# A change to a kernel

A Trainium2 kernel in raw Bass. Each change is traced through the code before it is run; then its result is given, and at the end why.

## The inputs

The reference program's inputs, by name, type and shape:

~~~text
L0_attn_hidden_states: float32 [2, 1024, 256]
L0_attn_Wqkv_w: float32 [4096, 256]
L0_attn_Wqkv_b: float32 [4096]
L0_attn_lambda_q1: float32 [128]
L0_attn_lambda_k1: float32 [128]
L0_attn_lambda_q2: float32 [128]
L0_attn_lambda_k2: float32 [128]
L0_attn_subln_w: float32 [256]
L0_attn_out_w: float32 [256, 2048]
L0_attn_out_b: float32 [256]
L0_ffn_W1: float32 [1024, 256]
L0_ffn_W2: float32 [256, 1024]
L0_ffn_W3: float32 [1024, 256]
L1_attn_Wq: float32 [256, 256]
L1_attn_bq: float32 [256]
L1_attn_Wk: float32 [256, 256]
L1_attn_bk: float32 [256]
L1_attn_Wv: float32 [256, 256]
L1_attn_bv: float32 [256]
L1_attn_Wo: float32 [256, 256]
L1_attn_bo: float32 [256]
L1_ffn_w12: float32 [8, 256, 256]
L1_ffn_w3: float32 [8, 256, 128]
L1_ffn_router_w: float32 [8, 256]
L1_ffn_expert_bias: float32 [8]
L1_ffn_sw1: float32 [1024, 256]
L1_ffn_sw2: float32 [1024, 256]
L1_ffn_sw3: float32 [256, 1024]
~~~

## The kernel

This version passes the check below. Parts that the changes do not touch are left out, as marked.

~~~python
from contextlib import ExitStack
import numpy as np
import concourse.bass as bass
from concourse import mybir
F32 = mybir.dt.float32
F32R = mybir.dt.float32r
BF16 = mybir.dt.bfloat16
ACT = mybir.ActivationFunctionType
ALU = mybir.AluOpType
AX = mybir.AxisListType
P = 128
B, T, HID = 2, 1024, 256
NT = T // P
KC = HID // P
HALF = 512
# ... lines 16 to 23 left out
UNITS0 = 12
SPLIT_STEPS = (8, 9, 10, 11)
# ... lines 26 to 34 stand in the diff
CH_F0, CH_SHARED, CH_ROUTED = 8, 8, 8
EXPERTS = 8
# ... lines 37 to 42 left out
def program(nc, d, ctx):
    def sem(name):
        return ctx.enter_context(nc.semaphore(name))
    def sb(name, shape, dt=F32, scope=ctx):
        return scope.enter_context(nc.sbuf_tensor(name, shape, dt))
    ps = [ctx.enter_context(nc.psum_tensor(f"ps{i}", [P, 2 * HALF], F32)) for i in range(4)]
    ring = [ps[0][:, 0:HALF], ps[0][:, HALF:], ps[1][:, 0:HALF], ps[1][:, HALF:]]
    xt_bank = [ps[2][:, 0:HALF], ps[2][:, HALF:], ps[3][:, 0:HALF], ps[3][:, HALF:]]
    X = sb("X", [P, NT, HID])
# ... lines 52 to 59 stand in the diff
    bb = sb("bb", [P, 4])
    rsel = sb("rsel", [P, 32])
    rbias = sb("rbias", [P, EXPERTS])
    first = sb("first", [P, EXPERTS])
# ... lines 64 to 73 left out
    with ExitStack() as s:
        mask_raw = sb("mask_raw", [P, P], F32, s)
# ... lines 76 to 85 left out
    with ExitStack() as s:
# ... lines 87 to 96 left out
        with ExitStack() as r:
            ramp = sb("ramp", [HEADS1, T], F32, r)
            ramp_hl = sb("ramp_hl", [HEADS1, 2, T], F32R, r)
            ones = sb("ones", [HEADS1, T], F32, r)
            zeros = sb("zeros", [2, T], F32, r)
        E1 = [sb(f"E1_{i}", [P, T], F32, s) for i in range(2)]
        E2 = [sb(f"E2_{i}", [P, T], F32, s) for i in range(2)]
        PT_h = [sb(f"PT_h{i}", [P, T], F32R, s) for i in range(2)]
        PT_l = [sb(f"PT_l{i}", [P, T], F32R, s) for i in range(2)]
# ... lines 106 to 113 left out
        On = [sb(f"On{i}", [P, 2, E0], F32, s) for i in range(2)]
        OT_h = [sb(f"OT_h{i}", [P, 4, P], F32R, s) for i in range(2)]
# ... lines 116 to 121 stand in the diff
    Wv_l = sb("Wv_l", [P, 2, KC, HID], F32R, s)
    Rw_raw = sb("Rw_raw", [P, KC, P], F32, s)
    Rw_h = sb("Rw_h", [P, KC, P], F32R, s)
    Rw_l = sb("Rw_l", [P, KC, P], F32R, s)
    Fw_raw = [sb(f"Fw_raw{i}", [P, FFN_COLS], F32, s) for i in range(2)]
    Wb_raw = sb("Wb_raw", [P, KC, 4 * P], F32, s)
# ... lines 128 to 137 stand in the diff
        LG = Hf[0]
        sc = sb("sc", [P, NT, EXPERTS], F32, s)
        sel = sb("sel", [P, NT, EXPERTS], F32, s)
        ta = sb("ta", [P, NT, EXPERTS], F32, s)
        tb = sb("tb", [P, NT, EXPERTS], F32, s)
        comb_oh = sb("comb_oh", [P, 2, NT, EXPERTS], F32, s)
        comb, oh = comb_oh[:, 0], comb_oh[:, 1]
        tm = sb("tm", [P, NT], F32, s)
# ... lines 146 to 160 stand in the diff
    w2_in = sem("w2_in")
    x_in = sem("x_in")
# ... lines 163 to 173 left out
    pre_dve = sem("pre_dve")
# ... lines 175 to 243 left out
    filled = sem("filled")
# ... lines 245 to 251 left out
    rows_ready = sem("rows_ready")
    rows_out = sem("rows_out")
# ... lines 254 to 260 stand in the diff
    nm_both = sem("nm_both")
    nm_hi = sem("nm_hi")
    nm_lo = sem("nm_lo")
    nt_ps = sem("nt_ps")
    n_done = sem("n_done")
    t_ready = sem("t_ready")
    t_used = sem("t_used")
    pv1_done = sem("pv1_done")
    ots_done = [sem("ots_done0"), sem("ots_done1")]
# ... lines 270 to 280 left out
    def tile(i, n=P):
# ... lines 282 to 288 stand in the diff
        return ps[2 if alone and t % 2 else 3][:, HALF:]
    def root_cols(a, half):
        return a.rearrange("p (h t) -> p h t", h=2)[:, :, tile(half, NT // 2)]
    def v_bank(t):
        return ps[3 - t % 2][:, HALF:HALF + E0]
# ... lines 294 to 300 left out
    def out0(s, late):
# ... lines 302 to 304 left out
        if not NT <= s < NT + NT // 2:
# ... lines 306 to 325 stand in the diff
                body(q, False)
        else:
            body(0, False)
        body(n - 1, True)
# ... lines 330 to 336 stand in the diff
        return kb, max(half, kb * P), half + HALF
    LN_B = 4 * NT
    UNITS_IT = UNITS0 + NT
# ... lines 340 to 345 stand in the diff
        def load_wa(g):
            sp.dma_start(Wa_raw[:], d["wa"][g]).then_inc(wa_in, 16)
        def load_ba(g):
            sp.dma_start(ba[:], d["ba"][g]).then_inc(ba_in, 16)
# ... lines 350 to 369 stand in the diff
            sp.dma_start(Fw_raw[j % 2][:, 0:2 * KC * P], d["fa"][c]).then_inc(fw_in[j % 2], 16)
# ... lines 371 to 373 left out
        sp.dma_start(w2a[:], d["w2"]).then_inc(w2_in, 16)
# ... lines 375 to 377 left out
        for t, src in ((ident, "ident"), (mask_raw, "mask"), (bb, "bb"), (rsel, "rsel"), (subln, "subln")):
            sp.dma_start(t[:], d[src]).then_inc(const_in, 16)
        for t, src in ((rows_bc, "rows"), (lam_in, "lam"), (rbias, "rbias"), (first, "first")):
            sp.dma_start(t[:], d[src].partition_broadcast(P)).then_inc(const_in, 16)
# ... lines 382 to 386 left out
        for r in range(2):
            sp.dma_start(d["krows"][:, r], ones[:]).then_inc(rows_out, 16)
        sp.dma_start(d["krows"][:, 2:4], ramp_hl[:].bitcast(F32)).then_inc(rows_out, 16)
        sp.dma_start(d["qrows"][0:2], zeros[:]).then_inc(rows_out, 16)
        sp.dma_start(d["qrows"][2:4], ones[0:2]).then_inc(rows_out, 16)
        sp.wait_ge(w2_out, 16)
        sp.wait_ge(rows_out, 80)
        with sp.Fori(0, B) as b:
# ... lines 395 to 407 left out
            sp.dma_start(Wv_raw[:], d["wvo"]).then_inc(wv_in, 16)
            sp.dma_start(Rw_raw[:], d["rw"]).then_inc(rw_in, 16)
            sp.dma_start(Wb_raw[:], d["wb"]).then_inc(wb_in, 16)
# ... lines 411 to 416 left out
            for c in range(2, CH_SHARED):
                if c == QUAD:
# ... lines 419 to 421 left out
                    for e in range(EXPERTS):
                        src = d["combs"].rearrange("(t e) p -> e t p", e=EXPERTS)[e]
                        sp.dma_start(comb_bc[:, e], src.partition_broadcast(P)).then_inc(comb_in, 16)
# ... lines 425 to 429 left out
            for q in range(STORES):
                sp.wait_ge(ln_done, LN_B * b + LN_B - NT + (q + 1) * (NT // STORES))
                t = slice(q * (NT // STORES), (q + 1) * (NT // STORES))
                sp.dma_start(d["out"][b].rearrange("(t p) n -> p t n", p=P)[:, t], X[:, t]).then_inc(out_done, 16)
        sp.wait_ge(out_done, 16 * STORES * B + 1)
    @block.tensor
    def _(pe):
# ... lines 437 to 485 left out
        def attn0_group(b, g, out, last):
# ... lines 487 to 495 left out
            def scores(n):
# ... lines 497 to 501 left out
                for m in range(2):
                    if n >= 1:
                        pe.wait_ge(exp_done[m], STEPS0 * it + n)
# ... lines 505 to 511 stand in the diff
                i = n % NT
                if n < NT:
                    pe.wait_ge(v_lo, NT * it + n + 1)
                pe.wait_ge(pt_lo, STEPS0 * it + n + 1)
                if n >= 1:
                    pe.wait_ge(o_done, STEPS0 * it + n)
                for kb in range(i + 1):
                    mm = pass3(pe, ps[3][:, 0:E0], PT_h[n % 2][:, tile(kb)], PT_l[n % 2][:, tile(kb)], V_h[:, kb, :], V_l[:, kb, :],
                               kb == 0, kb == i)
                mm.then_inc(pv_done, 1)
            def transpose_p(n):
# ... lines 523 to 527 left out
                for kb in range(n % NT + 1):
# ... lines 529 to 620 left out
                mm = pass3(pe, ring[n % 2], Wb_h[:, c, w], Wb_l[:, c, w], XT_h[:, c, x], XT_l[:, c, x], c == 0, c == KC - 1)
            mm.then_inc(u_mm, 1)
# ... lines 623 to 638 stand in the diff
            for i in range(4):
                mm = nc.tensor.transpose(ps[3][:, tile(i)], nmax1_cols[:, 4 * h + i, :].bitcast(F32), ident[:])
# ... lines 641 to 667 stand in the diff
                for half in range(2):
                    pe.wait_ge(ots_done[half], H + 2)
                for t in range(NT):
                    mm = nc.tensor.matmul(ps[3][:, HALF + tile(t, 32).start:HALF + tile(t, 32).stop], OTs[:, tile(t)], rsel[:],
                                          start=True, stop=True)
                mm.then_inc(o_ps, 1)
            for kind, n in slot1(h):
                if kind == "a":
                    score_piece(b, h + 1, n)
                elif kind == "t":
                    score_piece_t(n)
                elif kind == "n":
# ... lines 680 to 690 stand in the diff
                for c in range(KC):
                    for r in range(2):
                        mm = nc.tensor.transpose(xt_bank[j][:, c * 2 * P + r * P:c * 2 * P + (r + 1) * P],
                                                 O1[:, 2 * j + r, tile(c)], ident[:])
# ... lines 695 to 716 left out
        def router_weights(b):
            pe.wait_ge(rt_dve, R_B * b + R_B)
            nc.tensor.transpose(ps[0][:, 0:P], comb_oh[:].rearrange("p a t e -> p (a t e)"), ident[:]).then_inc(ct_ps, 1)
        for h in range(2):
            transpose_x(0, 0, h)
        pe.wait_ge(pre_dve, 8)
# ... lines 723 to 727 left out
        with pe.Fori(0, B) as b:
# ... lines 729 to 732 left out
            pe.wait_ge(pre_dve, 13)
# ... lines 734 to 741 left out
            for kind, n in FIRST1:
# ... lines 743 to 747 left out
                elif kind == "V":
                    values1(b, n)
                elif kind == "a":
                    if n == PIECES1 - 1:
                        pe.wait_ge(o_zero, b + 1)
                        pe.wait_ge(v1_done, NT * b + NT)
# ... lines 754 to 760 stand in the diff
            ffn(b, 1, CH_F0, CH_SHARED + CH_ROUTED)
            for h in range(2):
                transpose_x(b + 1, 0, h)
    @block.scalar
    def _(act):
        def x_parts(b, k, h):
            for j in (2 * h, 2 * h + 1):
                act.wait_ge(xt_ps, LN_B // 2 * b + 4 * k + j + 1)
                nc.scalar.copy(XT_h[:, :, tile(j, 2 * P)], xt_bank[j].rearrange("p (c n) -> p c n", c=KC)).then_inc(xt_hi, 1)
# ... lines 770 to 772 left out
        def split_wa(it, i):
            if i == 0:
                act.wait_ge(wa_in, 16 * it + 16)
                q = slice(2 * D0, UNITS0 // 2 * D0)
# ... lines 777 to 779 left out
            nc.scalar.copy(Wa_h[part], Wa_raw[part]).then_inc(wa_hi, 1)
# ... lines 781 to 784 left out
        def take0(it, u):
            if u < UNITS0:
                act.wait_ge(pj_mm, UNITS_IT * it + u + 1)
                dst = K_h[:, u // 2, tile(u % 2, HALF)] if u < 4 else \
                    Q_h[:, (u - 4) // 4, (u - 4) // 2 % 2, tile(u % 2, HALF)]
                nc.scalar.activation(dst, ring[u % 4], ACT.Identity, bias=ba[:, u // 2:u // 2 + 1]).then_inc(pj_hi, 1)
        def out_root(it, half):
            act.wait_ge(or_var, 2 * it + half + 1)
            nc.scalar.activation(root_cols(orms[:, 1], half), root_cols(orms[:, 0], half), ACT.Sqrt).then_inc(or_act, 1)
        def out_high(it, t, alone=False):
# ... lines 795 to 797 left out
            nc.scalar.copy(OT_h[t % 2][:], out_bank(t, alone).rearrange("p (c n) -> p c n", c=4)).then_inc(ot_hi, 1)
        def attn0_group(b, g, out, last):
# ... lines 800 to 804 left out
            def high(n):
# ... lines 806 to 809 left out
                nc.scalar.copy(PT_h[n % 2][:, 0:w], ps[2][:, 0:w]).then_inc(pt_hi, 1)
            def squares(n):
                act.wait_ge(o_done, STEPS0 * it + n + 1)
                act.wait_ge(sq_done, STEPS0 * it + n + 1)
                nc.scalar.activation(sq_junk[:].unsqueeze(1), O[:, n % NT, bass.ds(g % 2 * 2 + n // NT, 1), :], ACT.Square,
                                     accum_out=ssq[:, bass.ds(g % 2 * STEPS0 + n, 1)]).then_inc(sq_done, 1)
            for s in range(STEPS0):
# ... lines 817 to 821 left out
                for m, e in ((0, E1[s % 2]), (1, E2[s % 2])):
# ... lines 823 to 825 left out
                    nc.scalar.activation(e[:, 0:w], ps[m][:, 0:w], ACT.Exp, bias=nmax[:, s % 4, m:m + 1],
                                         accum_out=lsum[:, s % 4, m:m + 1]).then_inc(exp_done[m], 1)
                for t in v_tiles(s):
                    act.wait_ge(pj_dve, UNITS_IT * it + UNITS0 + t + 1)
                    nc.scalar.copy(V_h[:, t, :], O[:, t, bass.ds(g % 2 * 2 + 1, 1), :]).then_inc(v_hi, 1)
# ... lines 831 to 837 left out
            for kind, n in tail0(last):
# ... lines 839 to 848 left out
                elif kind == "v":
                    if n == STEPS0 - 2:
# ... lines 851 to 853 left out
                        nc.scalar.copy(Wo_h[:], Wo_raw[:]).then_inc(wo_hi, 1)
# ... lines 855 to 865 left out
        def ffn_split(b, c, j):
            cc = b * CHUNKS + c
            act.wait_ge(fw_in[j % 2], b * (CHUNKS * 16) + (c + (2 - j % 2)) * 16)
            nc.scalar.copy(Fw_h[j][:], Fw_raw[j % 2][:]).then_inc(fw_hi, 1)
        def ffn(b, c0, chunks, routed_from):
            def body(q, last, routed=False):
                for j in range(QUAD):
# ... lines 873 to 877 left out
                    for h in range(2):
                        act.wait_ge(gate_mm, 2 * cc + h + 1)
                        act.wait_ge(gu_used, 2 * cc + h + 1)
                        nc.scalar.activation(silu_g[h][:], ps[2 + h][:, 0:HALF], ACT.Silu).then_inc(silu_done, 1)
                        if routed:
                            act.wait_ge(hm_done, 2 * (b * EXPERTS + (c - (CH_F0 + CH_SHARED))) + h + 1)
                        else:
                            act.wait_ge(gu_used, 2 * cc + h + 3)
                        nc.scalar.copy(H_h[j % 2][:, tile(h, HALF)], Hf[j % 2][:, tile(h, HALF)]).then_inc(h_hi, 1)
            if routed_from is None:
                quads(act, chunks // QUAD, body)
            else:
                with act.Fori(0, (routed_from - c0) // QUAD) as q:
                    body(q, False)
                for q in range((routed_from - c0) // QUAD, chunks // QUAD):
                    body(q, q == chunks // QUAD - 1, True)
        def split_wb(it):
            act.wait_ge(wb_in, 16 * it + 16)
            nc.scalar.copy(Wb_h[:], Wb_raw[:]).then_inc(wb_hi, 1)
        def project1(b, n):
            r, h = unit1(n)
            act.wait_ge(u_mm, 8 * b + n + 1)
            nc.scalar.activation(QK_h[:, r, tile(h, HALF)], ring[n % 2], ACT.Identity, bias=bb[:, r:r + 1]).then_inc(u_hi, 1)
# ... lines 901 to 916 stand in the diff
                elif kind == "c" and n == 0:
                    act.wait_ge(pv1_done, 3 * H + 1 + 3)
                    nc.scalar.copy(OTs[:, 0:HALF], ps[2][:, 0:HALF]).then_inc(ots_done[0], 1)
        def attn1_out(b):
            for j in range(NT // 2):
                act.wait_ge(o1t_ps, 4 * b + j + 1)
                nc.scalar.copy(O1T_h[:, :, tile(j, 2 * P)],
                               xt_bank[j].rearrange("p (c n) -> p c n", c=KC)).then_inc(o1t_hi, 1)
        def router(b):
            act.wait_ge(lg_t, b + 1)
            nc.scalar.activation(ta[:], ps[1][:].rearrange("p (t n) -> p t n", t=NT)[:, :, 0:EXPERTS], ACT.Exp,
                                 scale=-1.0).then_inc(sig_exp, 1)
# ... lines 929 to 937 left out
        act.wait_ge(pre_dve, 13)
        nc.scalar.activation(lam_exp[:], lam_sum[:], ACT.Exp).then_inc(pre_act, 1)
        with act.Fori(0, B) as b:
# ... lines 941 to 952 left out
            nc.scalar.copy(Wv_h[:], Wv_raw[:]).then_inc(wv_hi, 1)
# ... lines 954 to 957 left out
            for kind, n in FIRST1:
                if kind == "U":
# ... lines 960 to 966 stand in the diff
            attn1_out(b)
# ... lines 968 to 978 left out
    def _(dve):
# ... lines 980 to 985 left out
        def residual(b, k, t, y):
            nc.vector.tensor_tensor(X[:, t, :], y, X[:, t, :], ALU.add).then_inc(z_done, 1)
        def stats(b, k, t):
            dve.wait_ge(z_done, LN_B * b + NT * k + t + 1)
            nc.vector.bn_stats(st[:, t, :], X[:, t, :]).then_inc(ln_st, 1)
# ... lines 991 to 1018 left out
        def take0(it, u):
            h, l = (K_h, K_l) if u < 4 else (Q_h, Q_l)
            at = (slice(None), u // 2) if u < 4 else (slice(None), (u - 4) // 4, (u - 4) // 2 % 2)
# ... lines 1022 to 1026 left out
        def out_mean(it, g, half):
            dve.wait_ge(sq_done, STEPS0 * it + (STEPS0 if half else STEPS0 - NT // 2) + 1)
            nc.vector.tensor_scalar(root_cols(orms[:, 0], half), root_cols(ssq[:, bass.ds(g % 2 * STEPS0, STEPS0)], half),
                                    1.0 / E0, EPS, ALU.mult, ALU.add).then_inc(or_var, 1)
        def out_rstd(it, half):
            dve.wait_ge(or_act, 2 * it + half + 1)
            nc.vector.reciprocal(root_cols(orstd[:], half), root_cols(orms[:, 1], half)).then_inc(or_done, 1)
            dve.wait_ge(or_done, 2 * it + half + 1)
# ... lines 1035 to 1045 left out
        def attn0_group(b, g, out, last):
            it = b * GROUPS0 + g
            def project_out(s, late):
                for kind, t in out0(s, late) if out else ():
# ... lines 1050 to 1053 left out
                    else:
                        dve.wait_ge(y_mm, NT * (it - 1) + t + 1)
                        nc.vector.tensor_tensor(X[:, t, :], ring[t % 2 * 2 + 1][:, 0:HID], X[:, t, :],
                                                ALU.add).then_inc(y_added, 1)
# ... lines 1058 to 1069 left out
            def output(n):
                dve.wait_ge(pv_done, STEPS0 * it + n + 1)
                nc.vector.tensor_scalar(O[:, n % NT, bass.ds(g % 2 * 2 + n // NT, 1), :],
                                        ps[3][:, 0:E0].unsqueeze(1), rsum[:, n % 8, 0:1], None,
                                        ALU.mult).then_inc(o_done, 1)
            for s in range(STEPS0):
# ... lines 1076 to 1086 left out
                for m in range(2):
                    dve.wait_ge(s_ready[m], STEPS0 * it + s + 1)
                    nc.vector.tensor_reduce(nmax[:, s % 4, m:m + 1], ps[m][:, 0:(s % NT + 1) * P], AX.X, ALU.max,
                                            negate=True).then_inc(nmax_ready[m], 1)
                for t in v_tiles(s):
                    dve.wait_ge(pj_mm, UNITS_IT * it + UNITS0 + t + 1)
                    nc.vector.tensor_tensor(O[:, t, bass.ds(g % 2 * 2 + 1, 1), :], v_bank(t).unsqueeze(1),
                                            bva[:].unsqueeze(1), ALU.add).then_inc(pj_dve, 1)
# ... lines 1095 to 1123 left out
        def ffn(b, layer, c0, chunks, routed):
            if not routed:
# ... lines 1126 to 1128 left out
                nc.vector.memset(ps[1][:], 0.0).then_inc(y_zero, 1)
                if layer == 1:
                    dve.wait_ge(ct_ps, b + 1)
                    nc.vector.tensor_copy(combT[:], ps[0][0:NT * EXPERTS, 0:P]).then_inc(ct_copy, 1)
                    dve.wait_ge(ct_copy, b + 1)
                    nc.vector.memset(ps[0][:, 0:HALF], 0.0).then_inc(y_zero, 1)
            with dve.Fori(0, chunks // QUAD) as q:
                for j in range(QUAD):
                    c = q * QUAD + (c0 + j)
                    cc = b * CHUNKS + c
                    for h in range(2):
# ... lines 1140 to 1145 left out
                        if routed:
                            dve.wait_ge(gu_used, 2 * cc + h + 3)
                            dve.wait_ge(comb_in, EXPERTS * 16 * b + EXPERTS * 16)
                            nc.vector.tensor_tensor(Hf[j % 2][:, n], Hf[j % 2][:, n],
                                                    comb_bc[:, bass.ds(q * QUAD + j, 1), tile(h, 4)]
                                                    .rearrange("p e t n -> p (e t n)"), ALU.mult).then_inc(hm_done, 1)
        def ffn_out(b, k, c_end):
            def bank(t):
# ... lines 1154 to 1157 left out
            add_norm(b, k, bank, lambda t: ring[t // 2][:, tile(t % 2, HID)])
        def project1(b, n):
            r, h = unit1(n)
            dve.wait_ge(u_hi, 8 * b + n + 1)
            nc.vector.scalar_tensor_tensor(out=QK_l[:, r, tile(h, HALF)], in0=ring[n % 2], scalar=bb[:, r:r + 1],
                                           in1=QK_h[:, r, tile(h, HALF)].bitcast(F32), op0=ALU.add,
                                           op1=ALU.subtract).then_inc(u_lo, 1)
        def row_max(H, k):
# ... lines 1166 to 1173 stand in the diff
            tiles = tile(h, 4)
            dve.wait_ge(a_used, PIECES1 * H + k + 3)
            if h == 1:
                nc.vector.tensor_tensor(nmax1[:, tiles], nmax1_part[:, 0], nmax1_part[:, 1], ALU.min).then_inc(nm_both, 1)
                dve.wait_ge(nm_both, H + 1)
            full = nmax1[:, tiles].unsqueeze(2).to_broadcast([P, 4, 2])
            high, low = (nmax1_cols[:, tiles, MAX_ROW + i::SLOT1] for i in range(2))
            nc.vector.tensor_copy(high, full).then_inc(nm_hi, 1)
            dve.wait_ge(nm_hi, 2 * H + h + 1)
            nc.vector.tensor_tensor(low, full, high.bitcast(F32), ALU.subtract).then_inc(nm_lo, 1)
        def attn1_head(b, h):
            H = HEADS1 * b + h
            def output(h):
                H = HEADS1 * b + h
                summed = ps[3][:, HALF:HALF + NT * 32].rearrange("p (t e) -> p t e", t=NT)
                dve.wait_ge(o_ps, H + 1)
                nc.vector.reciprocal(rsum1[:], summed[:, :, D1]).then_inc(rs1_done, 1)
                dve.wait_ge(rs1_done, H + 1)
                nc.vector.tensor_tensor(O1[:, :, tile(h, D1)], summed[:, :, 0:D1],
                                        rsum1[:].unsqueeze(2).to_broadcast([P, NT, D1]), ALU.mult).then_inc(o1_done, 1)
            for kind, n in slot1(h):
# ... lines 1195 to 1206 stand in the diff
                n = tile(j, 2 * P)
                nc.vector.tensor_tensor(O1T_l[:, :, n], xt_bank[j].rearrange("p (c n) -> p c n", c=KC),
# ... lines 1209 to 1212 left out
        def router(b):
            for h in range(2):
                dve.wait_ge(lg_mm, 2 * b + h + 1)
                nc.vector.tensor_copy(LG[:, tile(h, HALF)], ps[0][:, tile(h, HALF)]).then_inc(lg_copy, 1)
            dve.wait_ge(sig_exp, b + 1)
            done = [0]
            def then(ins):
                done[0] += 1
                ins.then_inc(rt_dve, 1)
                dve.wait_ge(rt_dve, R_B * b + done[0])
# ... lines 1223 to 1245 left out
            assert done[0] == R_B
        dve.wait_ge(w2_in, 32)
        src, dst = w2a, w2b
        for n, h in enumerate((1, 2, 4)):
            v, o = (a[:].rearrange("p (g r h) n -> p g r (h n)", r=2, h=h) for a in (src, dst))
            nc.vector.tensor_tensor(o[:, :, 0], v[:, :, 0], v[:, :, 1], ALU.add).then_inc(pre_dve, 1)
            nc.vector.tensor_tensor(o[:, :, 1], v[:, :, 0], v[:, :, 1], ALU.subtract).then_inc(pre_dve, 1)
            dve.wait_ge(pre_dve, 2 + 2 * n)
            src, dst = dst, src
# ... lines 1255 to 1257 left out
        nc.vector.tensor_copy(hada[:], hada_raw[:]).then_inc(pre_dve, 1)
        nc.vector.tensor_copy(w2_h[:], src[:]).then_inc(pre_hi, 1)
        dve.wait_ge(pre_hi, 1)
# ... lines 1261 to 1268 stand in the diff
                                           accum_out=lam_sum[:, k:k + 1]).then_inc(pre_dve, 1)
        nc.vector.tensor_scalar(subln[:], subln[:], 1.0 - LAMBDA_INIT, None, ALU.mult)
        dve.wait_ge(pre_act, 1)
        nc.vector.scalar_tensor_tensor(out=neglam[:], in0=lam_exp[:, 1:2], scalar=-LAMBDA_INIT, in1=lam_exp[:, 0:1],
                                       op0=ALU.add, op1=ALU.subtract).then_inc(pre_dve, 1)
        dve.wait_ge(pre_dve, 14)
# ... lines 1275 to 1280 left out
        with dve.Fori(0, B) as b:
# ... lines 1282 to 1288 left out
            attn0_group(b, GROUPS0 - 1, True, True)
            attn0_out(b)
# ... lines 1291 to 1297 stand in the diff
                        x_parts(b, 2, 1)
                    project1(b, n)
                elif kind == "V":
                    dve.wait_ge(v1_mm, NT * b + n + 1)
                    nc.vector.tensor_tensor(Vs[:, n, :, 0:D1], ring[2 + n % 2][:, 0:HID].rearrange("p (h e) -> p h e", h=HEADS1),
                                            rows_bc[:, 2, :].rearrange("p (h e) -> p h e", h=HEADS1),
                                            ALU.add).then_inc(v1_done, 1)
                    if n == 0:
# ... lines 1306 to 1312 stand in the diff
            router(b)
# ... lines 1314 to 1319 left out
    def _(pool):
        def low(dst, full, high):
            return nc.gpsimd.tensor_tensor(dst, full, high.bitcast(F32), ALU.subtract)
        def split_wa(it, i):
            pool.wait_ge(wa_hi, 4 * it + i + 1)
            part = (slice(None), i // 2, tile(i % 2, PROJ0 // 2))
            low(Wa_l[part], Wa_raw[part], Wa_h[part]).then_inc(wa_lo, 1)
        def attn0_group(b, g, last):
            it = b * GROUPS0 + g
            for n in range(STEPS0):
# ... lines 1330 to 1336 left out
                nc.gpsimd.tensor_tensor(e1, e1, e2, ALU.add).then_inc(p_ready, 1)
# ... lines 1338 to 1372 left out
        def add_bias(src, row):
            nc.gpsimd.tensor_tensor(X[:], src[:], rows_bc[:, row, :].unsqueeze(1).to_broadcast([P, NT, HID]),
                                    ALU.add).then_inc(xb_done, 1)
        def ffn(b, c0, chunks):
            def body(q, last):
                for j in range(QUAD):
                    c = q * QUAD + (c0 + j)
                    if not (last and j == QUAD - 1):
                        ffn_split(b, c + 1, (j + 1) % QUAD)
                    for h in range(2):
                        n = tile(h, HALF)
                        pool.wait_ge(h_hi, 2 * (b * CHUNKS + c) + h + 1)
# ... lines 1385 to 1391 stand in the diff
            low(Wb_l[:], Wb_raw[:], Wb_h[:]).then_inc(wb_lo, 1)
# ... lines 1393 to 1396 left out
        for free in (a_used, t_used):
            pool.sem_inc(free, 2)
        pool.sem_inc(pv1_done, 3)
        for free in (*ots_done, o1_done):
# ... lines 1401 to 1406 left out
        with pool.Fori(0, B) as b:
# ... lines 1408 to 1412 left out
                attn0_group(b, g, False)
# ... lines 1414 to 1419 stand in the diff
            pool.wait_ge(xt_ps, LN_B // 2 * b + 12)
            add_bias(X, 1)
# ... lines 1422 to 1426 left out
def kernel(**inputs):
# ... lines 1428 to 1431 left out
    def rows(w):
        return w.T.reshape(-1, P, w.shape[0]).transpose(1, 0, 2)
# ... lines 1434 to 1481 left out
    d["krows"] = nc.dram_tensor("krows", (HEADS1, 4, T), F32, kind="Internal").ap()
    d["qrows"] = nc.dram_tensor("qrows", (4, T), F32, kind="Internal").ap()
    d["combs"] = nc.dram_tensor("combs", (NT * EXPERTS, P), F32, kind="Internal").ap()
# ... lines 1485 to 1487 left out
~~~

## The check

Each version is built for the chip and then run in the instruction-level simulator with its race detector on. The run must end, and the outputs must be finite and agree with the reference within bounds. A version can fail by a data race, a semaphore race, a deadlock, NaN or inf, wrong values, a read of memory that it has not written, or a refusal by the build. The simulator fills memory that was never written with NaN and refuses most reads of bytes that still belong to an earlier tile. The race detector takes semaphore waits and drains, with what follows from them, as order. Queue order serves between TensorE's matmuls and transposes, except in the row-tile case below; on another engine it does not order a compute instruction's write after an earlier compute instruction's read, whatever the distance. It also counts as data races, when nothing orders them, two engines on one PSUM bank and 32-partition quadrant, reads included; two matmuls from different row tiles of one tiling mode into one bank and quadrant; and two Pool instructions in which different Q7 cores both read or both write the same 16 partitions, the cores being counted from each operand's start partition. A wait on an engine's compute instruction covers its earlier compute instructions. Most reads of SBUF or PSUM bytes last written under another tensor's name are refused, padding included.

## Change 1, to the kernel above

~~~diff
--- before.py
+++ after.py
@@ -26,9 +26,10 @@
 STEPS0 = 2 * NT
 HEADS1, D1 = 16, 16
 SLOT1 = 64
-ROWS1 = 52
+LOW_K1 = 48
 PAIRS1 = 4
-STACK_LOADS = 8
+BUFS1 = 4
+STACK_LOADS = 4
 PIECES1 = 12
 MAX_ROW = 32
 SCALE1 = float(D1 ** -0.5)
@@ -52,8 +53,8 @@
     XT_h = sb("XT_h", [P, KC, T], F32R)
     XT_l = sb("XT_l", [P, KC, T], F32R)
     ident = sb("ident", [P, P])
-    ident_bf = sb("ident_bf", [P, P], BF16)
-    mask_bf = sb("mask_bf", [P, P], BF16)
+    ident_r = sb("ident_r", [P, P], F32R)
+    mask_r = sb("mask_r", [P, P], F32R)
     rows_bc = sb("rows_bc", [P, 3, HID])
     subln = sb("subln", [P, KC])
     eps_col = sb("eps_col", [P, 1])
@@ -116,6 +117,7 @@
         OT_l = [sb(f"OT_l{i}", [P, 4, P], F32R, s) for i in range(2)]
     s = ctx
     Vs = sb("Vs", [P, NT, HEADS1, 32], F32, s)
+    causal = sb("causal", [P, HALF], BF16, s)
     nmax1_cols = sb("nmax1_cols", [P, NT, P], F32R, s)
     Wv_raw = sb("Wv_raw", [P, 2, KC, HID], F32, s)
     Wv_h = sb("Wv_h", [P, 2, KC, HID], F32R, s)
@@ -128,10 +130,10 @@
     Wb_h = sb("Wb_h", [P, KC, 4 * P], F32R, s)
     Wb_l = sb("Wb_l", [P, KC, 4 * P], F32R, s)
     with ExitStack() as s:
+        comb_bc = sb("comb_bc", [P, EXPERTS, NT, P], F32, s)
         Fw_h = [sb(f"Fw_h{i}", [P, FFN_COLS], F32R, s) for i in range(QUAD)]
         Fw_l = [sb(f"Fw_l{i}", [P, FFN_COLS], F32R, s) for i in range(QUAD)]
         silu_g = [sb(f"silu_g{i}", [P, HALF], F32, s) for i in range(2)]
-        comb_bc = sb("comb_bc", [P, EXPERTS, NT, P], F32, s)
         Hf = [sb(f"Hf{i}", [P, T], F32, s) for i in range(2)]
         H_h = [sb(f"H_h{i}", [P, T], F32R, s) for i in range(2)]
         H_l = [sb(f"H_l{i}", [P, T], F32R, s) for i in range(2)]
@@ -146,15 +148,16 @@
         combT = sb("combT", [NT * EXPERTS, P], F32, s)
         Xn = sb("Xn", [P, NT, HID], F32, s)
     with ExitStack() as s:
+        QS = sb("QS", [P, BUFS1, T], F32R, s)
+        KS = sb("KS", [P, PAIRS1, T], F32R, s)
         QK_h = sb("QK_h", [P, 4, T], F32R, s)
         QK_l = sb("QK_l", [P, 4, T], F32R, s)
-        QS = sb("QS", [P, PAIRS1, T], F32R, s)
-        KS = sb("KS", [P, PAIRS1, T], F32R, s)
         PT = sb("PT", [P, PIECES1, HALF], F32, s)
         nmax1 = sb("nmax1", [P, NT], F32, s)
         nmax1_part = sb("nmax1_part", [P, 2, NT // 2], F32, s)
         rsum1 = sb("rsum1", [P, NT], F32, s)
-        OTs = sb("OTs", [P, T], F32, s)
+        OTs = Wv_raw[:].rearrange("p a c n -> p (a c n)")
+        masked = Wb_raw
         O1 = sb("O1", [P, NT, HID], F32, s)
         O1T_h, O1T_l = QS[:, 0:KC], QS[:, KC:2 * KC]
     const_in = sem("const_in")
@@ -254,7 +257,8 @@
     u_mm = sem("u_mm")
     u_hi = sem("u_hi")
     u_lo = sem("u_lo")
-    stack_in = [sem(f"stack_in{i}") for i in range(2 * PAIRS1)]
+    ks_in = [sem(f"ks_in{i}") for i in range(PAIRS1)]
+    qs_in = [sem(f"qs_in{i}") for i in range(BUFS1)]
     o_zero = sem("o_zero")
     a_ready = sem("a_ready")
     a_used = sem("a_used")
@@ -282,7 +286,7 @@
         return slice(i * n, (i + 1) * n)
     def key_span(i):
         w = (i + 1) * P
-        return [(a, min(max(w, a + 2 * P), a + HALF)) for a in range(0, w, HALF)]
+        return [(a, min(w, a + HALF)) for a in range(0, w, HALF)]
     def v_tiles(s):
         return (2 * s, 2 * s + 1) if s < 2 else (s + 2,) if s + 2 < NT else ()
     def out_bank(t, alone):
@@ -306,20 +310,20 @@
             return []
         return [("t", i) for i in (t + late,) if i < NT] + [("y", t - 1 + late)]
     def slot1(h):
-        order = """t0 t1 a0 a1 o0 t2 a2 a3 n1 t3 a4 a5 t4 t5 v0 t6 a6 a7 t7 n0 t8 a8 a9 t9 v1 t10 a10 t11 a11
-                   v2 c0 c1""".split()
+        order = """t0 a0 t1 a1 n1 w2 a2 t2 a3 t3 a4 a5 c1 t4 a6 t5 v0 a7 o0 t6 n0 a8 t7 c0 t8 a9 t9 v1 a10 t10 a11
+                   t11""".split()
         tokens = [(x.rstrip("0123456789"), int(x.lstrip("abcdefghijklmnopqrstuvwxyz"))) for x in order]
         if h == 0:
-            tokens.remove(("o", 0))
+            tokens = [t for t in tokens if t[0] not in ("w", "o") and t != ("c", 1)]
         if h == HEADS1 - 1:
-            tokens = [t for t in tokens if t[0] != "a" and t != ("n", 0)] + [("end", 0)]
+            tokens = [t for t in tokens if t[0] != "a" and t != ("n", 0)]
+        if h == HEADS1:
+            tokens = [("w", 2), ("c", 1), ("o", 0)]
         return tokens
     FIRST1 = [(x.rstrip("0123456789"), int(x.lstrip("abcdefghijklmnopqrstuvwxyzVU"))) for x in
               """U0 U1 V0 V1 U2 U3 V2 V3 U4 U5 V4 V5 U6 U7 V6 V7 a0 a1 a2 a3 a4 a5 a6 a7 a8 a9 n0 a10 a11""".split()]
     def unit1(n):
         return 2 * (n // 4) + n % 2, n // 2 % 2
-    def slot_rows(h, n=ROWS1):
-        return slice(h % 2 * SLOT1, h % 2 * SLOT1 + n)
     def quads(eng, n, body):
         if n > 2:
             with eng.Fori(0, n - 1) as q:
@@ -330,7 +334,7 @@
     def a_piece(k):
         i, a = (k, 0) if k < 4 else (4 + (k - 4) // 2, (k - 4) % 2 * HALF)
         z = min((i + 1) * P, a + HALF)
-        return i, a, z, max(z, a + 2 * P)
+        return i, a, z, z
     def t_piece(k):
         kb = k % 4 + (4 if k >= 8 else 0)
         half = 0 if k < 4 else HALF
@@ -340,6 +344,7 @@
     R_B = 20
     STORES = 4
     CONSTS = 9
+    FILLS = 8
     block = ctx.enter_context(nc.Block())
     @block.sync
     def _(sp):
@@ -350,20 +355,28 @@
             sp.dma_start(bva[:], d["bva"][g].partition_broadcast(P)).then_inc(ba_in, 16)
         def load_stack(b, p):
             half, slot = p // PAIRS1, p % PAIRS1
+            q, k = 2 * half, 2 * half + 1
+            if p == 0:
+                sp.wait_ge(filled, FILLS * b + FILLS)
+                sp.nop(nofuse=True)
             if slot == 0:
                 sp.wait_ge(u_lo, 8 * b + 4 * half + 4)
+            if p >= PAIRS1:
+                sp.wait_ge(t_ready, PIECES1 * (HEADS1 * b + 2 * (p - PAIRS1) + 2))
+            ks = KS[:, slot].bitcast(F32)
             for h in (2 * p, 2 * p + 1):
                 at, heads = h % 2 * SLOT1, slice(h % 8 * D1, h % 8 * D1 + D1)
-                if half:
-                    sp.wait_ge(t_ready, PIECES1 * (HEADS1 * b + h - 2 * PAIRS1 + 1))
-                done = stack_in[h % (2 * PAIRS1)]
-                q, k = 2 * half, 2 * half + 1
-                for dst, row, src in ((QS, at, QK_h[heads, q]), (KS, at, QK_h[heads, k]), (QS, at + D1, QK_l[heads, q]),
-                                      (KS, at + D1, QK_h[heads, k]), (QS, at + ROWS1 - D1, QK_h[heads, q]),
-                                      (KS, at + ROWS1 - D1, QK_l[heads, k])):
-                    sp.dma_start(dst[row:row + D1, slot].bitcast(F32), src.bitcast(F32)).then_inc(done, 16)
-                for dst, src in ((QS, d["qrows"]), (KS, d["krows"][h])):
-                    sp.dma_start(dst[at + MAX_ROW:at + MAX_ROW + 4, slot].bitcast(F32), src).then_inc(done, 16)
+                for row, src in ((at, QK_h), (at + D1, QK_h), (at + LOW_K1, QK_l)):
+                    sp.dma_start(ks[row:row + D1], src[heads, k].bitcast(F32)).then_inc(ks_in[slot], 16)
+                sp.dma_start(ks[at + MAX_ROW:at + MAX_ROW + 4], d["krows"][h]).then_inc(ks_in[slot], 16)
+            for h in (2 * p, 2 * p + 1):
+                at, heads = h % 2 * SLOT1, slice(h % 8 * D1, h % 8 * D1 + D1)
+                if h >= BUFS1:
+                    sp.wait_ge(t_ready, PIECES1 * (HEADS1 * b + h - BUFS1 + 1))
+                qs, done = QS[:, h % BUFS1].bitcast(F32), qs_in[h % BUFS1]
+                for row, src in ((at, QK_h), (at + D1, QK_l), (at + LOW_K1, QK_h)):
+                    sp.dma_start(qs[row:row + D1], src[heads, q].bitcast(F32)).then_inc(done, 16)
+                sp.dma_start(qs[at + MAX_ROW:at + MAX_ROW + 4], d["qrows"]).then_inc(done, 16)
         def load_chunk(b, c, j, down):
             cc = b * CHUNKS + c
             sp.wait_ge(fw_lo, cc + 1)
@@ -505,7 +518,7 @@
                     for a, z in key_span(i):
                         mm = pass3(pe, ps[m][:, a:z], Q_h[:, h, m, tile(i)], Q_l[:, h, m, tile(i)],
                                    K_h[:, m, a:z], K_l[:, m, a:z], True, True)
-                    mm = nc.tensor.matmul(ps[m][:, tile(i)], ident_bf[:], mask_bf[:],
+                    mm = nc.tensor.matmul(ps[m][:, tile(i)], ident_r[:], mask_r[:],
                                           start=False, stop=True, skip_group_check=True)
                     mm.then_inc(s_ready[m], 1)
             def weigh_values(n):
@@ -623,16 +636,15 @@
         def score_piece(b, h, k):
             H = HEADS1 * b + h
             if k == 0:
-                pe.wait_ge(stack_in[h % (2 * PAIRS1)], 16 * STACK_LOADS * (2 * b + h // (2 * PAIRS1) + 1))
+                pe.wait_ge(ks_in[h // 2 % PAIRS1], 32 * STACK_LOADS * (2 * b + h // (2 * PAIRS1) + 1))
+                pe.wait_ge(qs_in[h % BUFS1], 16 * STACK_LOADS * (HEADS1 // BUFS1 * b + h // BUFS1 + 1))
             if h == 0 and k < 2:
                 pe.wait_ge(u_lo, 8 * b + 7 + k)
             pe.wait_ge(a_used, PIECES1 * H + k + 1)
             i, a, z, scored = a_piece(k)
-            bank, slot, at = ps[0][:, tile(k % 2, HALF)], h // 2 % PAIRS1, slot_rows(h)
-            mm = nc.tensor.matmul(bank[:, 0:scored - a], QS[at, slot, tile(i)], KS[at, slot, a:scored], start=True, stop=True)
-            if z == (i + 1) * P:
-                mm = nc.tensor.matmul(bank[:, z - P - a:z - a], ident_bf[:], mask_bf[:], start=False, stop=True,
-                                      skip_group_check=True)
+            bank = ps[0][:, tile(k % 2, HALF)]
+            mm = nc.tensor.matmul(bank[:, 0:z - a], QS[:, h % BUFS1, tile(i)], KS[:, h // 2 % PAIRS1, a:z], start=True,
+                                  stop=True)
             mm.then_inc(a_ready, 1)
         def max_rows(H, h):
             pe.wait_ge(nm_lo, 2 * H + h + 1)
@@ -641,27 +653,28 @@
             mm.then_inc(nt_ps, 1)
         def attn1_head(b, h):
             H = HEADS1 * b + h
-            def score_piece_t(k):
-                if k in (0, 4):
-                    pe.wait_ge(n_done, 2 * H + (2 if k else 1))
-                pe.wait_ge(t_used, PIECES1 * H + k + 1)
-                kb, a, z = t_piece(k)
-                bank, base = ps[1][:, tile(k % 2, HALF)], z - HALF
-                n, slot, at = min(a, z - 2 * P), h // 2 % PAIRS1, slot_rows(h)
-                mm = nc.tensor.matmul(bank[:, n - base:], KS[at, slot, tile(kb)], QS[at, slot, n:z], start=True, stop=True)
+            def score_piece_t(n):
+                if n in (0, 4):
+                    pe.wait_ge(n_done, 2 * H + (2 if n else 1))
+                pe.wait_ge(t_used, PIECES1 * H + n + 1)
+                kb, a, z = t_piece(n)
+                bank, base = ps[1][:, tile(n % 2, HALF)], z - HALF
+                mm = nc.tensor.matmul(bank[:, a - base:], KS[:, h // 2 % PAIRS1, tile(kb)], QS[:, h % BUFS1, a:z],
+                                      start=True, stop=True)
                 if a == kb * P:
-                    mm = nc.tensor.matmul(bank[:, a - base:a - base + P], mask_bf[:], ident_bf[:], start=False, stop=True,
+                    mm = nc.tensor.matmul(bank[:, a - base:a - base + P], mask_r[:], ident_r[:], start=False, stop=True,
                                           skip_group_check=True)
                 mm.then_inc(t_ready, 1)
-            def weigh_values(rd):
-                pe.wait_ge(t_used, PIECES1 * H + 4 * rd + 4 + 2)
-                if rd < 2:
-                    pe.wait_ge(ots_done[rd], H + 1)
+            def weigh_values(h, wave):
+                H = HEADS1 * b + h
+                pe.wait_ge(t_used, PIECES1 * H + 4 * wave + 4 + 2)
+                if wave < 2:
+                    pe.wait_ge(ots_done[wave], H + 1)
                 for c in range(4):
-                    kb, a, z = t_piece(4 * rd + c)
+                    kb, a, z = t_piece(4 * wave + c)
                     mm = nc.tensor.matmul(ps[2][32 * c:32 * c + 32, a:z], Vs[:, kb, h, :],
-                                          PT[:, 4 * rd + c, a - (z - HALF):], start=rd < 2, stop=True,
-                                          skip_group_check=rd == 2, tile_position=(0, 32 * c))
+                                          PT[:, 4 * wave + c, a - (z - HALF):], start=wave < 2, stop=True,
+                                          skip_group_check=wave == 2, tile_position=(0, 32 * c))
                 mm.then_inc(pv1_done, 1)
             def output(H):
                 pe.wait_ge(o1_done, H + 1)
@@ -680,11 +693,11 @@
                     pe.wait_ge(n_done, 2 * H + 2 - n)
                     max_rows(H + 1 - n, n)
                 elif kind == "v":
-                    weigh_values(n)
+                    weigh_values(h, n)
+                elif kind == "w":
+                    weigh_values(h - 1, n)
                 elif kind == "o":
                     output(H - 1)
-                elif kind == "end":
-                    output(H)
         def attn1_out(b):
             pe.wait_ge(o1_done, HEADS1 * b + HEADS1 + 1)
             for j in range(NT // 2):
@@ -754,7 +767,7 @@
                     score_piece(b, 0, n)
                 elif kind == "n":
                     max_rows(b * HEADS1, n)
-            for h in range(HEADS1):
+            for h in range(HEADS1 + 1):
                 attn1_head(b, h)
             attn1_out(b)
             router(b)
@@ -901,16 +914,17 @@
         def max_rows(b, h, half):
             rows = slice(h % 2 * SLOT1 + MAX_ROW, h % 2 * SLOT1 + MAX_ROW + 2)
             act.wait_ge(nt_ps, 2 * (HEADS1 * b + h) + half + 1)
-            nc.scalar.copy(QS[rows, h // 2 % PAIRS1, tile(half, HALF)], ps[3][rows, 0:HALF]).then_inc(n_done, 1)
+            nc.scalar.copy(QS[rows, h % BUFS1, tile(half, HALF)], ps[3][rows, 0:HALF]).then_inc(n_done, 1)
         def attn1_head(b, h):
             H = HEADS1 * b + h
             for kind, n in slot1(h):
                 if kind == "t":
                     kb, a, z = t_piece(n)
+                    at = a - (z - HALF)
                     if n % 4 == 0:
                         act.wait_ge(pv1_done, 3 * H + n // 4 + 1)
                     act.wait_ge(t_ready, PIECES1 * H + n + 1)
-                    nc.scalar.activation(PT[:, n, a - (z - HALF):], ps[1][:, n % 2 * HALF + a - (z - HALF):(n % 2 + 1) * HALF],
+                    nc.scalar.activation(PT[:, n, at:], ps[1][:, n % 2 * HALF + at:(n % 2 + 1) * HALF],
                                          ACT.Exp, scale=SCALE1).then_inc(t_used, 1)
                 elif kind == "n":
                     max_rows(b, h + 1 - n, n)
@@ -960,7 +974,7 @@
                     project1(b, n)
                 elif kind == "n":
                     max_rows(b, 0, n)
-            for h in range(HEADS1):
+            for h in range(HEADS1 + 1):
                 attn1_head(b, h)
             act.wait_ge(rw_in, 16 * b + 16)
             nc.scalar.copy(Rw_h[:], Rw_raw[:]).then_inc(rw_hi, 1)
@@ -1166,8 +1180,14 @@
             i, a, z, _ = a_piece(k)
             dst = nmax1[:, i:i + 1] if i < 4 else nmax1_part[:, k % 2, i - 4:i - 3]
             dve.wait_ge(a_ready, PIECES1 * H + k + 1)
-            nc.vector.tensor_reduce(dst, ps[0][:, k % 2 * HALF:k % 2 * HALF + z - a], AX.X, ALU.max,
-                                    negate=True).then_inc(a_used, 1)
+            if z == (i + 1) * P:
+                dve.nop(nofuse=True)
+                nc.vector.tensor_tensor_reduce(out=masked[:, k % 2, 0:z - a], in0=ps[0][:, k % 2 * HALF:k % 2 * HALF + z - a],
+                                               in1=causal[:, HALF - (z - a):], scale=-1.0, scalar=3e38, op0=ALU.add,
+                                               op1=ALU.min, accum_out=dst).then_inc(a_used, 1)
+            else:
+                nc.vector.tensor_reduce(dst, ps[0][:, k % 2 * HALF:(k % 2 + 1) * HALF], AX.X, ALU.max,
+                                        negate=True).then_inc(a_used, 1)
             if k not in (3, PIECES1 - 1):
                 return
             h = 0 if k == 3 else 1
@@ -1195,12 +1215,10 @@
                 if kind == "a":
                     row_max(H + 1, n)
                 elif kind == "c" and n == 1:
-                    dve.wait_ge(pv1_done, 3 * H + 3 + 3)
+                    dve.wait_ge(pv1_done, 3 * H + 3)
                     nc.vector.tensor_copy(OTs[:, HALF:], ps[2][:, HALF:]).then_inc(ots_done[1], 1)
                 elif kind == "o":
                     output(h - 1)
-                elif kind == "end":
-                    output(h)
         def attn1_out(b):
             for j in range(NT // 2):
                 dve.wait_ge(o1t_hi, 4 * b + j + 1)
@@ -1261,8 +1279,8 @@
         nc.vector.tensor_tensor(w2_l[:], src[:], w2_h[:].bitcast(F32), ALU.subtract).then_inc(pre_dve, 1)
         dve.wait_ge(const_in, CONSTS * 16)
         nc.vector.memset(eps_col[:], EPS).then_inc(pre_dve, 1)
-        nc.vector.tensor_copy(ident_bf[:], ident[:]).then_inc(pre_dve, 1)
-        nc.vector.tensor_copy(mask_bf[:], mask_raw[:]).then_inc(pre_dve, 1)
+        nc.vector.tensor_copy(ident_r[:], ident[:]).then_inc(pre_dve, 1)
+        nc.vector.tensor_copy(mask_r[:], mask_raw[:]).then_inc(pre_dve, 1)
         for k in range(2):
             nc.vector.tensor_tensor_reduce(out=lam_prod[:, k, :], in0=lam_in[:, 2 * k, :], in1=lam_in[:, 2 * k + 1, :],
                                            scale=1.0, scalar=0.0, op0=ALU.mult, op1=ALU.add,
@@ -1291,7 +1309,7 @@
             x_parts(b, 1, 1)
             ffn(b, 0, 0, CH_F0, False)
             ffn_out(b, 1, CH_F0)
-            dve.wait_ge(filled, 2 * b + 2)
+            dve.wait_ge(filled, FILLS * b + FILLS)
             for kind, n in FIRST1:
                 if kind == "U":
                     if n == 2:
@@ -1306,7 +1324,7 @@
                         nc.vector.memset(ps[2][:, 0:HALF], 0.0).then_inc(o_zero, 1)
                 elif kind == "a":
                     row_max(b * HEADS1, n)
-            for h in range(HEADS1):
+            for h in range(HEADS1 + 1):
                 attn1_head(b, h)
             attn1_out(b)
             x_parts(b, 3, 1)
@@ -1385,7 +1403,8 @@
                         low(H_l[j % 2][:, n], Hf[j % 2][:, n], H_h[j % 2][:, n]).then_inc(h_lo, 1)
                     if c0 == 0 and c < len(fills):
                         nc.gpsimd.memset(*fills[c]).then_inc(filled, 1)
-            fills = [(nmax1_cols[:].bitcast(F32), 0.0), (Vs[:], 1.0)]
+            fills = [(nmax1_cols[:].bitcast(F32), 0.0), (Vs[:], 1.0)] + \
+                [(a[:, tile(i, 2)].bitcast(F32), 0.0) for a in (QS, KS) for i in range(2)]
             quads(pool, chunks // QUAD, body)
         def split_wb(it):
             pool.wait_ge(wb_hi, it + 1)
@@ -1414,6 +1433,8 @@
             attn0_group(b, GROUPS0 - 1, True)
             attn0_out(b)
             ffn(b, 0, CH_F0)
+            nc.gpsimd.memset(causal[:, 0:HALF - P], 0.0).then_inc(filled, 1)
+            nc.gpsimd.tensor_copy(causal[:, HALF - P:], mask_r[:].bitcast(F32)).then_inc(filled, 1)
             pool.wait_ge(wv_hi, b + 1)
             low(Wv_l[:], Wv_raw[:], Wv_h[:]).then_inc(wv_lo, 1)
             split_wb(b)
~~~

### Trace

1. Diff in order.
 - Constants: `LOW_K1 = 48`, `BUFS1 = 4`, `STACK_LOADS` 8 to 4, `FILLS = 8`.
 - `ident_r`/`mask_r` become F32R; new `causal` bf16 [P, 512].
 - `comb_bc` moves first in the FFN scope. `QS` and `KS` move first in the attention scope, with `QS` indexed by `h % BUFS1`.
 - `OTs` becomes a view of `Wv_raw`, `masked` becomes `Wb_raw`.
 - `stack_in` splits into `ks_in`, `qs_in`.
 - `key_span`, `a_piece` and `score_piece_t` stop widening.
 - `slot1` is reordered with `w2`, and a slot 16 is added.
 - `load_stack` is rewritten; score matmuls contract over 128 rows.
 - The row max on the diagonal uses `tensor_tensor_reduce`.
 - Pool fills grow to 6 in the FFN plus 2 for `causal`.

2. Masks. `ident_r` and `mask_r` are written by DVE `tensor_copy` into F32R and read by PE as a pair of one dtype. `mask_r[:], ident_r[:]` gives mask transposed, as the bf16 pair did. `causal` is written by two Pool instructions on separate columns; both operands are SBUF. Closed.

3. Zeros. Does a 128-row contraction read unwritten or foreign rows? An even head fills rows 0-15, 16-31, 32-35 and 48-63; an odd head the same plus 64. Rows 36-47, and the other head's rows in `QS`, must be zero. Four fills cover `QS[:, 0:2]`, `QS[:, 2:4]` and the same for `KS`. `CH_F0 // QUAD` is 2, so c is a Python integer 0..7 and all six fills are issued. Since 4 is even, buffer h % 4 always keeps the same parity, so the other half stays zero. The fills repeat each batch, after `O1T` has dirtied `QS`.

4. Is the zeroed memory clobbered before use? `comb_bc` is 8*8*128*4 = 32768 bytes; `QS` and `KS` are 16384 each, 32768 together. Only `comb_bc` shares those bytes in the FFN scope, and it is loaded in layer 1, after the router has consumed the attention result. `Fw_h`/`Fw_l` lie over `QK_h`/`QK_l`, which are written after FFN 0. The previous batch's `comb_bc` reads by DVE precede the current `h_hi` that Pool waits on. Closed by the byte count.

5. Fill order. SP waits `filled` at 8b+8 (6+2 increments each batch), then a `nop`, then the loads. PE reaches the zero rows through `ks_in`/`qs_in`, hence after the fills. DVE waits for 8b+8 before `causal` and `Vs`.

6. Load counts. Per pair `ks_in` gets 8 DMAs = 128; the wait is 32*4*(2b + h//8 + 1): 128 for h=0, 256 for h=8 and h=15. Per head `qs_in` gets 64; the wait is 64*(4b + h//4 + 1): 64 at h=0, 128 at h=4, 256 at h=15. Batch 1 starts from 256 for both, and h=0 asks 384 of `ks_in` (256+128) and 320 of `qs_in` (256+64). They agree. Could later loads fill a count early? `QS` for head h waits `t_ready` 12(16b+h-3), so head h-4 is finished; `KS` for p=4 waits 12*(16b+2), heads 0 and 1. Each semaphore serves one buffer, which the Trainium skill's DMA page asks for.

7. Deadlock among loads? Head 4's query needs head 0's t pieces, and PE asks for head 4 only in slot 3. Head 8 needs head 4, asked for in slot 7. No cycle. The placement of the `load_stack` calls is left out.

8. Slot order, H in the middle. `w2` of H-1 waits `t_used` 12(H-1)+14 = 12H+2, which is 2 primed plus all earlier pieces. DVE `c1` waits `pv1_done` 3H+3 = 3 primed + 3H, all waves through H-1. `v1` waits `ots_done[1]` H+1 = 1 + H copies, so bank 1 of ps[2] is not overwritten under `c1`. ACT t0, t4, t8 wait 3H+1, 3H+2, 3H+3, the waves that read those PT pieces in H-1. All match.

9. `OTs` hazard: ACT `c0` waits only for `v0`, and `v0` is before `o0` on PE. Can it overwrite columns that `output(H-1)` reads? ACT first executes t6 and t7, waiting `t_ready` 12H+7; PE issues t6 after `o0`, and that wait covers the earlier matmuls. For `c1` DVE has already waited `o_ps` of H-2. Closed.

10. Progress: PE `o0` needs `c1`, which DVE does after a5; PE has issued a5 before `o0`. DVE a6 and a7 are issued before `o0` too. DVE's own `o0` follows PE's, and PE a8 needs only a6. Slot 0 drops w, o and c1. Slot 15 drops a and n0. Slot 16 runs w2, c1, o0 and finishes head 15. `attn1_out` then waits 16b+17: 1 primed plus 16(b+1). Agreed.

11. Max rows. `n0` in slot h writes columns 0:512 of the next head's `QS`; a0-a3, which read them, are earlier on PE. `n1` writes columns 512 and up, while t0-t3 read below 512; t4 waits `n_done` 2H+2. DVE overwrites `nmax1_part` at k=4 after `a_ready`, and PE issued `n1` before a4. For k=0 the earlier `n0` covers the first half.

12. Row max. scale -1 with min seeded by 3e38 yields the negated maximum. `causal[:, HALF-(z-a):]` ends with the mask block; widths 128 (k=0), 512 (k=3) and 128 (k=5) line up. `masked` is rewritten at the same k%2: do two DVE writes stand unordered? `a_ready` of k implies PE waited `a_used` 12H+k+1, which with 2 primed covers piece k-2. One input is PSUM and one SBUF, which the Trainium skill's PSUM page permits.

13. Borrowed storage. `Wb_raw` and `Wv_raw` keep their names. The DVE a pieces follow U7, whose PE pass reads `Wb_l`; `Wv_l` is similar through the V units. The PE waits on `wb_lo` and `wv_lo` are left out. The next batch's loads follow SP's `ln_done` waits of the current batch.

14. Narrow spans. `key_span(4)` is (0,512),(512,640); the readers use exactly w columns. Transposed pieces write from a and ACT reads from the same a. No unwritten PSUM is touched. Wave 0's missing columns still come from the ps[2] memset.

15. Space: permanent +512 and +1024 bytes; the attention scope loses 4096. The total cannot be formed.

16. Forecast: no fault found. The riskiest access is the `c0` write into `OTs` against PE's earlier `output`, closed by ACT's `t_ready` wait for t6. Remaining risk lies in left-out waits and in builder rules on F32R.

Verdict before the run: it passes the check (chance of passing: 82 in 100).

### Result

The version passed the check. It also gave the right result on a Trainium2 chip.

## Why change 1 passed

A near version produced NaN or inf:

~~~text
NonfiniteError: rsum1 has 13248 nonfinite elements, 80.859375%
~~~

From that version to this one:

~~~diff
--- before.py
+++ after.py
@@ -915,5 +915,5 @@
             rows = slice(h % 2 * SLOT1 + MAX_ROW, h % 2 * SLOT1 + MAX_ROW + 2)
             act.wait_ge(nt_ps, 2 * (HEADS1 * b + h) + half + 1)
-            nc.scalar.copy(QS[rows, h // 2 % PAIRS1, tile(half, HALF)], ps[3][rows, 0:HALF]).then_inc(n_done, 1)
+            nc.scalar.copy(QS[rows, h % BUFS1, tile(half, HALF)], ps[3][rows, 0:HALF]).then_inc(n_done, 1)
         def attn1_head(b, h):
             H = HEADS1 * b + h
~~~

The easiest place to break was the new `QS` layout. `load_stack` fills `QS[:, h % BUFS1]`, both score matmuls read `QS[:, h % BUFS1, ...]`, and ACT must put the negated row maximum in that same buffer: `nc.scalar.copy(QS[rows, h % BUFS1, tile(half, HALF)], ...)`. The code itself sets the rule: each writer and reader of a head's buffer must use one index.

The near version kept `h // 2 % PAIRS1` there. For 16 heads the two indices agree only at h = 0, 7, 8 and 15. The other twelve heads never get their own maxima. They keep the zeros from `d["qrows"]`, so their `Exp` is not shifted, unless another head's maxima land in those rows, as head 4's can in buffer 2, which head 6 uses. Their maxima also land in other buffers, for head 1 in rows 96 and 97 of buffer 0. `KS` holds ones there for the pair's other head, and the matmul now contracts all 128 rows.

Sums that vanish where `Exp` is not shifted likely gave the message `rsum1 has 13248 nonfinite elements`. 13248 at 80.859375% means 16384 elements, which fits one head's 128 x 8 broadcast to `D1` = 16. The message names no head.

The trace in hindsight. The forecast was right. Steps 3, 6 and 11 carried it: zero halves, load counts, and max rows in "the next head's `QS`". None of them quoted ACT's index, the line that the near version had wrong; step 16 ranked `c0` into `OTs` as riskiest instead.
Step 11 takes a roundabout guard in "DVE overwrites `nmax1_part` at k=4 after `a_ready`, and PE issued `n1` before a4": PE reads `nmax1_cols`. The only reader of `nmax1_part` is DVE's own min, closed by `dve.wait_ge(nm_both, H + 1)`.
The other counts recompute as given.
Step 3 rested on the value of `QUAD`, step 8 on the priming of `ots_done`, step 10 on that of `o1_done`, step 13 on the split waits, and steps 7 and 15 on load placement and space. The pass settles these for this version.

To carry over. When a change gives one operand of a shared stack its own buffer count, list every engine that writes or reads it, small row patches included, and evaluate each index for several heads. When a matmul widens to all partitions, also check that no writer leaves values in the other head's rows.
